# A change to a kernel

A Trainium2 kernel in Tile for eight cores. Each change is traced through the code before it is run; then its result is given, and at the end why.

## The inputs

From the reference program:

~~~python
kernel_name = 'mk_adj_preln_d1_adj_r2_c908dc'
_drawn_inputs = setup_float32
def setup_float32(seed: int=0):
    np.random.seed(seed)
    _w = jnp.asarray
    def _rec_inputs():
        import jax
        import jax.numpy as jnp
        _gk = jax.random.key(0)
        x = -8.776e-05 + 1 * jax.random.normal(jax.random.fold_in(_gk, 1), (10000, 128), jnp.float32)
        _a = jax.random.bernoulli(jax.random.fold_in(_gk, 2), 0.0002, (10000, 10000))
        _a = jnp.logical_or(_a, jnp.eye(10000, dtype=bool))
        _af = _a.astype(jnp.float32)
        _af = _af * jax.random.uniform(jax.random.fold_in(_gk, 3), (10000, 10000), jnp.float32, 0.05, 1)
        adj = _af
        return (x, adj)
    x, adj = _rec_inputs()
    def _L0_gnn_setup():
        import jax, jax.numpy as jnp
        import numpy as np
        N_USER = 10000
        N_ITEM = 10000
        HID = 128
        key = jax.random.key(0)
        k1, k2, k3, k4, k5, k6, k7 = jax.random.split(key, 7)
        scale = 1.0 / np.sqrt(HID)
        return {'user_feat': jax.random.normal(k1, (N_USER, HID), dtype=jnp.float32), 'item_feat': jax.random.normal(k2, (N_ITEM, HID), dtype=jnp.float32), 'adj': jax.random.uniform(k3, (N_USER, N_ITEM), dtype=jnp.float32), 'W_item': jax.random.uniform(k4, (HID, HID), dtype=jnp.float32, minval=-scale, maxval=scale), 'b_item': jax.random.uniform(k5, (HID,), dtype=jnp.float32, minval=-scale, maxval=scale), 'W_user': jax.random.uniform(k6, (HID, HID), dtype=jnp.float32, minval=-scale, maxval=scale), 'b_user': jax.random.uniform(k7, (HID,), dtype=jnp.float32, minval=-scale, maxval=scale)}
    _L0_gnn_all = _L0_gnn_setup()
    _L0_gnn_in = {k: v for k, v in _L0_gnn_all.items() if k in ('item_feat', 'W_item', 'b_item', 'W_user', 'b_user')}
    del _L0_gnn_all
    return {'x': x, 'adj': adj, 'L0_gnn_item_feat': _L0_gnn_in['item_feat'], 'L0_gnn_W_item': _L0_gnn_in['W_item'], 'L0_gnn_b_item': _L0_gnn_in['b_item'], 'L0_gnn_W_user': _L0_gnn_in['W_user'], 'L0_gnn_b_user': _L0_gnn_in['b_user']}
def setup_float32(seed=0):
    import zlib
    import numpy as np
    out = dict(_drawn_inputs(seed))
    spreads = {}
    factors = {}
    for name, (base, spread) in spreads.items():
        noise = np.random.default_rng([zlib.crc32(name.encode()), seed]).standard_normal(out[name].shape)
        drawn = base * np.exp(spread * noise) if base else spread * noise
        out[name] = jnp.asarray(drawn.astype(out[name].dtype))
    for name, factor in factors.items():
        out[name] = (out[name] * factor).astype(out[name].dtype)
    return out
def setup_inputs():
    return {k: jnp.asarray(v).astype(jnp.bfloat16) for k, v in setup_float32(0).items()}
~~~

## The kernel

This version passes the check below.

~~~python
from concourse import bass, mybir, masks
from concourse.libnrt import CoreAddress, get_dma_mask_from_physical
from concourse.replica_groups import logical_to_physical_core_id
BF = mybir.dt.bfloat16
F32 = mybir.dt.float32
U32 = mybir.dt.uint32
AF = mybir.ActivationFunctionType
OP = mybir.AluOpType
GROUP = [list(range(8))]
P = 128
R = 1250
NT = 10
NQ = 40
HQ = 20
def input_shard_spec():
    rows = (("core_a", "core_b", "hbm"), None)
    return {"adj": rows, "x": rows}
def peer(arm, rank):
    phys = logical_to_physical_core_id(arm.logical - arm.logical % 8 + rank, arm.node_id_4)
    to = CoreAddress.from_physical(phys)
    same = phys == arm.pa.phys
    return to, (0xFFFF if same else get_dma_mask_from_physical(arm.pa.phys, phys))
def kernel(tc, ins, outs):
    nc = tc.nc
    adj, x, out = ins["adj"], ins["x"], outs[0]
    feat = ins["L0_gnn_item_feat"]
    pid = nc.scalar.partition_id()
    q0 = nc.s_assert_within(nc.scalar.snap(5 * pid - (pid // 7)), 0, 34,
                            skip_runtime_bounds_check_because="partition_id is in range(8)")
    with (
        tc.sbuf_pool(name="const", bufs=1) as cp,
        tc.sbuf_pool(name="nat", bufs=6) as natp,
        tc.sbuf_pool(name="tr", bufs=6) as trp,
        tc.sbuf_pool(name="wk", bufs=2) as wk,
        tc.psum_pool(name="ps", bufs=2) as psp,
        tc.psum_pool(name="pso", bufs=3) as pso,
    ):
        fl = cp.tile([P, 12, P], BF, name="fl")
        nc.gpsimd.memset(fl[:, 10:12, :], 0.0)
        for a in range(4):
            src = feat[bass.ds(q0 * 64 + 2500 * a, 320), :].rearrange("(q c e) f -> c q (e f)", q=5, c=32, e=2)
            nc.scalar.dma_start(out=fl[32 * a:32 * a + 32, 0:10, :].rearrange("p (q e) f -> p q (e f)", e=2), in_=src)
        for a in range(4):
            nc.scalar.dma_start(
                out=fl[32 * a:32 * a + 2, 10:12, :].rearrange("p e f -> p (e f)"),
                in_=feat[2500 * a + 2496:2500 * a + 2500, :].rearrange("(c e) f -> c (e f)", e=2),
            )
        wi = cp.tile([P, P], BF, name="wi")
        wu = cp.tile([P, P], BF, name="wu")
        bias = cp.tile([P, 2, P], BF, name="bias")
        nc.gpsimd.memset(bias[:], 0.0)
        nc.sync.dma_start(out=wi[:], in_=ins["L0_gnn_W_item"][:, :])
        nc.sync.dma_start(out=wu[:], in_=ins["L0_gnn_W_user"][:, :])
        nc.sync.dma_start(out=bias[0:1, 0, :], in_=ins["L0_gnn_b_item"][:].rearrange("(o f) -> o f", o=1))
        nc.sync.dma_start(out=bias[0:1, 1, :], in_=ins["L0_gnn_b_user"][:].rearrange("(o f) -> o f", o=1))
        xs = cp.tile([P, NT, P], BF, name="xs")
        nc.gpsimd.memset(xs[:, 8:10, :], 0.0)
        ident = cp.tile([P, P], BF, name="ident")
        masks.make_identity(nc, ident[:])
        ones = cp.tile([P, P], BF, name="ones")
        nc.gpsimd.memset(ones[:], 0.0)
        nc.gpsimd.memset(ones[0:1, :], 1.0)
        tmask = cp.tile([P, 4, 32], BF, name="tmask")
        nc.gpsimd.memset(tmask[:], 0.0)
        nc.gpsimd.memset(tmask[0:1, :, 0:2], 1.0)
        eps = cp.tile([P, 1], F32, name="eps")
        nc.gpsimd.memset(eps[:], 1e-5)
        wT = cp.tile([P, 2, P], BF, name="wT")
        pw = psp.tile([P, 4, P], BF, name="ptr")
        nc.tensor.transpose(pw[:, 0, :], wi[:], ident[:])
        nc.tensor.transpose(pw[:, 1, :], wu[:], ident[:])
        nc.vector.tensor_copy(wT[:], pw[:, 0:2, :])
        hl = cp.tile([P, 12, P], BF, name="hl")
        fT = cp.tile([P, 12, P], BF, name="fT")
        for g in range(3):
            pt = psp.tile([P, 4, P], BF, name="ptr")
            for k in range(4):
                nc.tensor.transpose(pt[:, k, :], fl[:, 4 * g + k, :], ident[:])
            nc.vector.tensor_copy(fT[:, 4 * g:4 * g + 4, :], pt[:])
        for g in range(3):
            ph = psp.tile([P, 4, P], F32, name="ph")
            for k in range(4):
                u = 4 * g + k
                lb = tmask[:].rearrange("o a c -> o (a c)") if u >= 10 else ones[:]
                nc.tensor.matmul(ph[:, k, :], lhsT=lb, rhs=bias[:, 0, :], start=True, stop=False)
                nc.tensor.matmul(ph[:, k, :], lhsT=fT[:, u, :], rhs=wT[:, 0, :], start=False, stop=True)
            nc.scalar.copy(hl[:, 4 * g:4 * g + 4, :], ph[:])
        hs = cp.tile([P, 8, 10 * P], BF, name="hs")
        every = cp.tile([P, 7, 5, 2 * P], BF, name="every")
        osb = cp.tile([P, NT, P], BF, name="osb")
        def hblk(q, e):
            if q == 39:
                return hl[:, 10 + e, :]
            r, i = (q // 5, q % 5) if q < 35 else (7, q - 34)
            return hs[:, r, (2 * i + e) * P:(2 * i + e + 1) * P]
        with tc.collective(replica_groups=GROUP, shared_outs=[hs[:], every[:]], sems=6) as cc:
            for arm in tc.SwitchCoreId([mybir.EngineType.Pool], n=128):
                me = arm.logical % 8
                far_mask, near, far = 0, [], []
                src = hl[:, 0:10, :].rearrange("p u f -> p (u f)")
                for r in range(8):
                    to, m = peer(arm, r)
                    d = bass.Dst(hs[:, me, :], rid=to.rid, pnc=to.pnc, write_sem=cc.sems[0].sem)
                    if m == 0xFFFF:
                        near.append(d)
                    else:
                        far.append(d)
                        far_mask = m
                cc.remote_dma_fused([
                    bass.RemoteDMATransfer(dma_engine_mask=0xFFFF ^ far_mask, srcs=[src], dsts=near),
                    bass.RemoteDMATransfer(dma_engine_mask=far_mask, srcs=[src], dsts=far),
                ])
            cc.wait_inc(cc.sems[0], 64, acquire=[hs[:]])
            nc.sync.dma_start(out=xs[:, 0:8, :].rearrange("p (s e) f -> p s (e f)", e=2),
                              in_=x[0:1024, :].rearrange("(s p e) f -> p s (e f)", p=P, e=2))
            nc.sync.dma_start(out=xs[0:113, 8:10, :].rearrange("p e f -> p (e f)"),
                              in_=x[1024:1250, :].rearrange("(p e) f -> p (e f)", e=2))
            uT = cp.tile([P, NT, P], BF, name="uT")
            st = cp.tile([P, NT, 6], F32, name="st")
            mv = cp.tile([P, NT, 2], F32, name="mv")
            for t in range(NT):
                nc.vector.bn_stats(st[:, t, :], xs[:, t, :])
            for t in range(NT):
                nc.vector.bn_aggr(mv[:, t, :], st[:, t, :])
            rstd = cp.tile([P, NT], F32, name="rstd")
            nc.scalar.activation(rstd[:], mv[:, :, 1], AF.Sqrt, bias=eps[:], scale=1.0)
            nc.vector.reciprocal(rstd[:], rstd[:])
            un = cp.tile([P, NT, P], BF, name="un")
            for t in range(NT):
                nc.vector.tensor_scalar(un[:, t, :], xs[:, t, :], mv[:, t, 0:1], rstd[:, t:t + 1], OP.subtract, OP.mult)
            for t0 in range(0, NT, 4):
                n = min(4, NT - t0)
                pt = psp.tile([P, 4, P], BF, name="ptr")
                for k in range(n):
                    nc.tensor.transpose(pt[:, k, :], un[:, t0 + k, :], ident[:])
                nc.scalar.activation(uT[:, t0:t0 + n, :], pt[:, 0:n, :], AF.Relu)
            for t in range(NT):
                s, eo = t // 2, t % 2
                rows = adj[256 * s:256 * s + 256, :] if s < 4 else adj[1024:1250, :]
                rows = rows.rearrange("(m e) j -> e m j", e=2)[eo]
                po = pso.tile([P, P], F32, name="po")
                nc.tensor.matmul(po[:], lhsT=ones[:], rhs=bias[:, 1, :], start=True, stop=False)
                nc.tensor.matmul(po[:], lhsT=uT[:, t, :], rhs=wT[:, 1, :], start=False, stop=False)
                for hf in range(2):
                    nat = natp.tile([P, 4, 64 * HQ], BF, name="nat")
                    w = 1280 if hf == 0 else 1220
                    if hf == 1:
                        nc.gpsimd.memset(nat[:, :, 1220:1280], 0.0)
                    if s == 4:
                        nc.gpsimd.memset(nat[:, 3, 0:w], 0.0)
                    for a in range(4):
                        c0 = 2500 * a + 1280 * hf
                        nb = 4 if s < 4 else 3
                        nc.sync.dma_start(
                            out=nat[32 * a:32 * a + 32, 0:nb, 0:w],
                            in_=rows[0:32 * nb, c0:c0 + w].rearrange("(b r) j -> r b j", r=32))
                        if s == 4:
                            nc.sync.dma_start(out=nat[32 * a:32 * a + 17, 3, 0:w], in_=rows[96:113, c0:c0 + w])
                    tr = trp.tile([P, HQ, 4, 64], BF, name="tr")
                    nc.vector.transpose(
                        tr[:].bitcast(U32).rearrange("p q b r -> p b q r"),
                        nat[:].bitcast(U32).rearrange("p b (q r) -> p b q r", r=32))
                    for ql in range(HQ):
                        q = hf * HQ + ql
                        trv = tr[:, ql, :, :].rearrange("p b (r e) -> p (b r) e", e=2)
                        for e in range(2):
                            nc.tensor.matmul(po[:], lhsT=trv[:, :, e], rhs=hblk(q, e), start=False,
                                             stop=(q == NQ - 1 and e == 1))
                rl = wk.tile([P, P], F32, name="rl")
                nc.scalar.activation(rl[:], po[:], AF.Relu)
                nc.gpsimd.tensor_tensor(osb[:, t, :], rl[:], xs[:, t, :], OP.add)
                if eo == 1:
                    sem = cc.sems[1 + s]
                    for arm in tc.SwitchCoreId([mybir.EngineType.Pool], n=128):
                        me = arm.logical % 8
                        if me == 0:
                            total = sum(bin(peer(arm, r)[1]).count("1") for r in range(1, 8))
                            cc.wait_inc(sem, total, acquire=[every[:, :, s, :]])
                        else:
                            to, m = peer(arm, 0)
                            cc.remote_dma(every[:, me - 1, s, :], osb[:, t - 1:t + 1, :].rearrange("p e f -> p (e f)"),
                                          remote_sem=sem, pid=to.pnc, routing_id=to.rid, dma_engine_mask=m)
                    n = P if s < 4 else 113
                    nr = 2 * n
                    r0 = 256 * s
                    nc.scalar.dma_start(
                        out=out[r0:r0 + nr, :].rearrange("(p e) f -> p (e f)", e=2),
                        in_=osb[0:n, t - 1:t + 1, :].rearrange("p e f -> p (e f)"), cond=pid < 1)
                    dst = out[R:, :].rearrange("(k i) f -> i k f", k=7)[r0:r0 + nr]
                    nc.scalar.dma_start(
                        out=dst.rearrange("(p e) k f -> p k (e f)", e=2),
                        in_=every[0:n, :, s, :], cond=pid < 1)
~~~

## The check

Each version is built for the chip and then run in the instruction-level simulator with its race detector on. The run must end, and the outputs must be finite and agree with the reference within bounds. A version can fail by a data race, a semaphore race, a deadlock, NaN or inf, wrong values, a read of memory that it has not written, or a refusal by the build. The simulator fills memory that was never written with NaN and refuses most reads of bytes that still belong to an earlier tile. Tile gives a tile its slot at its first write; tiles of one tag take their slots in the order in which the code first writes them, while other ready work may be reordered; a deadlock over slots is found when the kernel is built.

## Change 1, to the kernel above

~~~diff
--- before.py
+++ after.py
@@ -10,11 +10,11 @@
 P = 128
 R = 1250
 NT = 10
-NQ = 40
-HQ = 20
+NNAT = 8
+LAST_SPLIT = [(20, 30), (30, 36), (36, 40)]
 def input_shard_spec():
     rows = (("core_a", "core_b", "hbm"), None)
-    return {"adj": rows, "x": rows}
+    return {"adj": rows, "x": rows, "L0_gnn_item_feat": (("core_b", "hbm"), None)}
 def peer(arm, rank):
     phys = logical_to_physical_core_id(arm.logical - arm.logical % 8 + rank, arm.node_id_4)
     to = CoreAddress.from_physical(phys)
@@ -25,168 +25,177 @@
     adj, x, out = ins["adj"], ins["x"], outs[0]
     feat = ins["L0_gnn_item_feat"]
     pid = nc.scalar.partition_id()
-    q0 = nc.s_assert_within(nc.scalar.snap(5 * pid - (pid // 7)), 0, 34,
-                            skip_runtime_bounds_check_because="partition_id is in range(8)")
     with (
         tc.sbuf_pool(name="const", bufs=1) as cp,
-        tc.sbuf_pool(name="nat", bufs=6) as natp,
         tc.sbuf_pool(name="tr", bufs=6) as trp,
-        tc.sbuf_pool(name="wk", bufs=2) as wk,
         tc.psum_pool(name="ps", bufs=2) as psp,
         tc.psum_pool(name="pso", bufs=3) as pso,
     ):
-        fl = cp.tile([P, 12, P], BF, name="fl")
-        nc.gpsimd.memset(fl[:, 10:12, :], 0.0)
-        for a in range(4):
-            src = feat[bass.ds(q0 * 64 + 2500 * a, 320), :].rearrange("(q c e) f -> c q (e f)", q=5, c=32, e=2)
-            nc.scalar.dma_start(out=fl[32 * a:32 * a + 32, 0:10, :].rearrange("p (q e) f -> p q (e f)", e=2), in_=src)
-        for a in range(4):
-            nc.scalar.dma_start(
-                out=fl[32 * a:32 * a + 2, 10:12, :].rearrange("p e f -> p (e f)"),
-                in_=feat[2500 * a + 2496:2500 * a + 2500, :].rearrange("(c e) f -> c (e f)", e=2),
-            )
+        fl = cp.tile([P, 10, 2 * P], BF, name="fl")
         wi = cp.tile([P, P], BF, name="wi")
         wu = cp.tile([P, P], BF, name="wu")
         bias = cp.tile([P, 2, P], BF, name="bias")
-        nc.gpsimd.memset(bias[:], 0.0)
+        ident = cp.tile([P, P], BF, name="ident")
+        ones = cp.tile([P, P], BF, name="ones")
+        eps = cp.tile([P, 1], F32, name="eps")
+        xs = cp.tile([P, NT, P], BF, name="xs")
+        nat = [cp.tile([P, 4, 1280], BF, name=f"nat{i}") for i in range(NNAT)]
         nc.sync.dma_start(out=wi[:], in_=ins["L0_gnn_W_item"][:, :])
-        nc.sync.dma_start(out=wu[:], in_=ins["L0_gnn_W_user"][:, :])
-        nc.sync.dma_start(out=bias[0:1, 0, :], in_=ins["L0_gnn_b_item"][:].rearrange("(o f) -> o f", o=1))
-        nc.sync.dma_start(out=bias[0:1, 1, :], in_=ins["L0_gnn_b_user"][:].rearrange("(o f) -> o f", o=1))
-        xs = cp.tile([P, NT, P], BF, name="xs")
-        nc.gpsimd.memset(xs[:, 8:10, :], 0.0)
-        ident = cp.tile([P, P], BF, name="ident")
+        nc.sync.dma_start(out=fl[:, 0:9, :], in_=feat[0:2304, :].rearrange("(q p e) f -> p q (e f)", p=P, e=2))
         masks.make_identity(nc, ident[:])
-        ones = cp.tile([P, P], BF, name="ones")
-        nc.gpsimd.memset(ones[:], 0.0)
-        nc.gpsimd.memset(ones[0:1, :], 1.0)
-        tmask = cp.tile([P, 4, 32], BF, name="tmask")
-        nc.gpsimd.memset(tmask[:], 0.0)
-        nc.gpsimd.memset(tmask[0:1, :, 0:2], 1.0)
-        eps = cp.tile([P, 1], F32, name="eps")
-        nc.gpsimd.memset(eps[:], 1e-5)
+        nc.vector.memset(fl[96:128, 9, :], 0.0)
+        nc.vector.memset(bias[:], 0.0)
+        nc.vector.memset(ones[:], 0.0)
+        nc.vector.memset(ones[0:1, :], 1.0)
+        nc.vector.memset(eps[:], 1e-5)
+        nc.vector.memset(xs[:, 8:10, :], 0.0)
+        nc.sync.dma_start(out=fl[0:98, 9, :], in_=feat[2304:2500, :].rearrange("(p e) f -> p (e f)", e=2))
+        nc.scalar.dma_start(out=bias[0:1, 0, :], in_=ins["L0_gnn_b_item"][:].rearrange("(o f) -> o f", o=1))
+        nc.scalar.dma_start(out=bias[0:1, 1, :], in_=ins["L0_gnn_b_user"][:].rearrange("(o f) -> o f", o=1))
+        nc.scalar.dma_start(out=wu[:], in_=ins["L0_gnn_W_user"][:, :])
+        nc.scalar.dma_start(out=xs[:, 0:8, :].rearrange("p (s e) f -> p s (e f)", e=2),
+                            in_=x[0:1024, :].rearrange("(s p e) f -> p s (e f)", p=P, e=2))
+        nc.scalar.dma_start(out=xs[0:113, 8:10, :].rearrange("p e f -> p (e f)"),
+                            in_=x[1024:1250, :].rearrange("(p e) f -> p (e f)", e=2))
+        for i in range(1, NNAT, 2):
+            nc.gpsimd.memset(nat[i][:, :, 1220:1280], 0.0)
         wT = cp.tile([P, 2, P], BF, name="wT")
         pw = psp.tile([P, 4, P], BF, name="ptr")
         nc.tensor.transpose(pw[:, 0, :], wi[:], ident[:])
-        nc.tensor.transpose(pw[:, 1, :], wu[:], ident[:])
-        nc.vector.tensor_copy(wT[:], pw[:, 0:2, :])
-        hl = cp.tile([P, 12, P], BF, name="hl")
-        fT = cp.tile([P, 12, P], BF, name="fT")
-        for g in range(3):
+        nc.scalar.copy(wT[:, 0, :], pw[:, 0, :])
+        hl = cp.tile([P, 20, P], BF, name="hl")
+        fT = cp.tile([P, 20, P], BF, name="fT")
+        flv = fl[:].rearrange("p q (e f) -> p (q e) f", e=2)
+        for g in range(5):
             pt = psp.tile([P, 4, P], BF, name="ptr")
             for k in range(4):
-                nc.tensor.transpose(pt[:, k, :], fl[:, 4 * g + k, :], ident[:])
+                nc.tensor.transpose(pt[:, k, :], flv[:, 4 * g + k, :], ident[:])
             nc.vector.tensor_copy(fT[:, 4 * g:4 * g + 4, :], pt[:])
-        for g in range(3):
+        for g in range(5):
             ph = psp.tile([P, 4, P], F32, name="ph")
             for k in range(4):
                 u = 4 * g + k
-                lb = tmask[:].rearrange("o a c -> o (a c)") if u >= 10 else ones[:]
-                nc.tensor.matmul(ph[:, k, :], lhsT=lb, rhs=bias[:, 0, :], start=True, stop=False)
+                nc.tensor.matmul(ph[:, k, :], lhsT=ones[:], rhs=bias[:, 0, :], start=True, stop=False)
                 nc.tensor.matmul(ph[:, k, :], lhsT=fT[:, u, :], rhs=wT[:, 0, :], start=False, stop=True)
             nc.scalar.copy(hl[:, 4 * g:4 * g + 4, :], ph[:])
-        hs = cp.tile([P, 8, 10 * P], BF, name="hs")
+        hs = cp.tile([P, 4, 20 * P], BF, name="hs")
         every = cp.tile([P, 7, 5, 2 * P], BF, name="every")
         osb = cp.tile([P, NT, P], BF, name="osb")
-        def hblk(q, e):
-            if q == 39:
-                return hl[:, 10 + e, :]
-            r, i = (q // 5, q % 5) if q < 35 else (7, q - 34)
-            return hs[:, r, (2 * i + e) * P:(2 * i + e + 1) * P]
-        with tc.collective(replica_groups=GROUP, shared_outs=[hs[:], every[:]], sems=6) as cc:
-            for arm in tc.SwitchCoreId([mybir.EngineType.Pool], n=128):
-                me = arm.logical % 8
-                far_mask, near, far = 0, [], []
-                src = hl[:, 0:10, :].rearrange("p u f -> p (u f)")
-                for r in range(8):
-                    to, m = peer(arm, r)
-                    d = bass.Dst(hs[:, me, :], rid=to.rid, pnc=to.pnc, write_sem=cc.sems[0].sem)
-                    if m == 0xFFFF:
-                        near.append(d)
-                    else:
-                        far.append(d)
-                        far_mask = m
-                cc.remote_dma_fused([
-                    bass.RemoteDMATransfer(dma_engine_mask=0xFFFF ^ far_mask, srcs=[src], dsts=near),
-                    bass.RemoteDMATransfer(dma_engine_mask=far_mask, srcs=[src], dsts=far),
-                ])
-            cc.wait_inc(cc.sems[0], 64, acquire=[hs[:]])
-            nc.sync.dma_start(out=xs[:, 0:8, :].rearrange("p (s e) f -> p s (e f)", e=2),
-                              in_=x[0:1024, :].rearrange("(s p e) f -> p s (e f)", p=P, e=2))
-            nc.sync.dma_start(out=xs[0:113, 8:10, :].rearrange("p e f -> p (e f)"),
-                              in_=x[1024:1250, :].rearrange("(p e) f -> p (e f)", e=2))
-            uT = cp.tile([P, NT, P], BF, name="uT")
-            st = cp.tile([P, NT, 6], F32, name="st")
-            mv = cp.tile([P, NT, 2], F32, name="mv")
+        uT = cp.tile([P, NT, P], BF, name="uT")
+        un = cp.tile([P, NT, P], BF, name="un")
+        st = cp.tile([P, NT, 6], F32, name="st")
+        mv = cp.tile([P, NT, 2], F32, name="mv")
+        rstd = cp.tile([P, NT], F32, name="rstd")
+        def user_branch():
             for t in range(NT):
                 nc.vector.bn_stats(st[:, t, :], xs[:, t, :])
             for t in range(NT):
                 nc.vector.bn_aggr(mv[:, t, :], st[:, t, :])
-            rstd = cp.tile([P, NT], F32, name="rstd")
             nc.scalar.activation(rstd[:], mv[:, :, 1], AF.Sqrt, bias=eps[:], scale=1.0)
             nc.vector.reciprocal(rstd[:], rstd[:])
-            un = cp.tile([P, NT, P], BF, name="un")
-            for t in range(NT):
-                nc.vector.tensor_scalar(un[:, t, :], xs[:, t, :], mv[:, t, 0:1], rstd[:, t:t + 1], OP.subtract, OP.mult)
+            for t in range(NT):
+                nc.vector.tensor_scalar(un[:, t, :], xs[:, t, :], mv[:, t, 0:1], rstd[:, t:t + 1],
+                                        OP.subtract, OP.mult)
+        def user_transposes():
+            pw = psp.tile([P, 4, P], BF, name="ptr")
+            nc.tensor.transpose(pw[:, 0, :], wu[:], ident[:])
+            nc.scalar.copy(wT[:, 1, :], pw[:, 0, :])
             for t0 in range(0, NT, 4):
                 n = min(4, NT - t0)
                 pt = psp.tile([P, 4, P], BF, name="ptr")
                 for k in range(n):
                     nc.tensor.transpose(pt[:, k, :], un[:, t0 + k, :], ident[:])
                 nc.scalar.activation(uT[:, t0:t0 + n, :], pt[:, 0:n, :], AF.Relu)
-            for t in range(NT):
-                s, eo = t // 2, t % 2
-                rows = adj[256 * s:256 * s + 256, :] if s < 4 else adj[1024:1250, :]
-                rows = rows.rearrange("(m e) j -> e m j", e=2)[eo]
-                po = pso.tile([P, P], F32, name="po")
-                nc.tensor.matmul(po[:], lhsT=ones[:], rhs=bias[:, 1, :], start=True, stop=False)
+        def hblk(q, e):
+            o = (2 * (q // 4) + e) * P
+            return hs[:, q % 4, o:o + P]
+        pos = {}
+        def load(t, hf):
+            s, eo = t // 2, t % 2
+            rows = adj[256 * s:256 * s + 256, :] if s < 4 else adj[1024:1250, :]
+            rows = rows.rearrange("(m e) j -> e m j", e=2)[eo]
+            n = nat[(2 * t + hf) % NNAT]
+            tr = trp.tile([P, 20, 4, 64], BF, name="tr")
+            parts = LAST_SPLIT if (t == NT - 1 and hf == 1) else [(20 * hf, 20 * hf + 20)]
+            for qa, qb in parts:
+                la = 64 * (qa - 20 * hf)
+                w = min(64 * qb, 2500) - 64 * qa
+                for a in range(4):
+                    c0 = 2500 * a + 64 * qa
+                    nb = 4 if s < 4 else 3
+                    nc.sync.dma_start(
+                        out=n[32 * a:32 * a + 32, 0:nb, la:la + w],
+                        in_=rows[0:32 * nb, c0:c0 + w].rearrange("(b r) j -> r b j", r=32))
+                    if s == 4:
+                        nc.sync.dma_start(out=n[32 * a:32 * a + 17, 3, la:la + w], in_=rows[96:113, c0:c0 + w])
+                ql = qa - 20 * hf
+                nq = qb - qa
+                nc.vector.transpose(
+                    tr[:, ql:ql + nq].bitcast(U32).rearrange("p q b r -> p b q r"),
+                    n[:, :, la:la + 64 * nq].bitcast(U32).rearrange("p b (q r) -> p b q r", r=32))
+            return tr
+        def mms(t, hf, tr):
+            if hf == 0:
+                pos[t] = pso.tile([P, P], F32, name="po")
+            po = pos[t]
+            for ql in range(20):
+                q = hf * 20 + ql
+                trv = tr[:, ql, :, :].rearrange("p b (r e) -> p (b r) e", e=2)
+                for e in range(2):
+                    nc.tensor.matmul(po[:], lhsT=trv[:, :, e], rhs=hblk(q, e), start=(q == 0 and e == 0), stop=False)
+            if hf == 1:
                 nc.tensor.matmul(po[:], lhsT=uT[:, t, :], rhs=wT[:, 1, :], start=False, stop=False)
-                for hf in range(2):
-                    nat = natp.tile([P, 4, 64 * HQ], BF, name="nat")
-                    w = 1280 if hf == 0 else 1220
-                    if hf == 1:
-                        nc.gpsimd.memset(nat[:, :, 1220:1280], 0.0)
-                    if s == 4:
-                        nc.gpsimd.memset(nat[:, 3, 0:w], 0.0)
-                    for a in range(4):
-                        c0 = 2500 * a + 1280 * hf
-                        nb = 4 if s < 4 else 3
-                        nc.sync.dma_start(
-                            out=nat[32 * a:32 * a + 32, 0:nb, 0:w],
-                            in_=rows[0:32 * nb, c0:c0 + w].rearrange("(b r) j -> r b j", r=32))
-                        if s == 4:
-                            nc.sync.dma_start(out=nat[32 * a:32 * a + 17, 3, 0:w], in_=rows[96:113, c0:c0 + w])
-                    tr = trp.tile([P, HQ, 4, 64], BF, name="tr")
-                    nc.vector.transpose(
-                        tr[:].bitcast(U32).rearrange("p q b r -> p b q r"),
-                        nat[:].bitcast(U32).rearrange("p b (q r) -> p b q r", r=32))
-                    for ql in range(HQ):
-                        q = hf * HQ + ql
-                        trv = tr[:, ql, :, :].rearrange("p b (r e) -> p (b r) e", e=2)
-                        for e in range(2):
-                            nc.tensor.matmul(po[:], lhsT=trv[:, :, e], rhs=hblk(q, e), start=False,
-                                             stop=(q == NQ - 1 and e == 1))
-                rl = wk.tile([P, P], F32, name="rl")
-                nc.scalar.activation(rl[:], po[:], AF.Relu)
-                nc.gpsimd.tensor_tensor(osb[:, t, :], rl[:], xs[:, t, :], OP.add)
-                if eo == 1:
-                    sem = cc.sems[1 + s]
-                    for arm in tc.SwitchCoreId([mybir.EngineType.Pool], n=128):
-                        me = arm.logical % 8
-                        if me == 0:
-                            total = sum(bin(peer(arm, r)[1]).count("1") for r in range(1, 8))
-                            cc.wait_inc(sem, total, acquire=[every[:, :, s, :]])
-                        else:
-                            to, m = peer(arm, 0)
-                            cc.remote_dma(every[:, me - 1, s, :], osb[:, t - 1:t + 1, :].rearrange("p e f -> p (e f)"),
-                                          remote_sem=sem, pid=to.pnc, routing_id=to.rid, dma_engine_mask=m)
-                    n = P if s < 4 else 113
-                    nr = 2 * n
-                    r0 = 256 * s
-                    nc.scalar.dma_start(
-                        out=out[r0:r0 + nr, :].rearrange("(p e) f -> p (e f)", e=2),
-                        in_=osb[0:n, t - 1:t + 1, :].rearrange("p e f -> p (e f)"), cond=pid < 1)
-                    dst = out[R:, :].rearrange("(k i) f -> i k f", k=7)[r0:r0 + nr]
-                    nc.scalar.dma_start(
-                        out=dst.rearrange("(p e) k f -> p k (e f)", e=2),
-                        in_=every[0:n, :, s, :], cond=pid < 1)
+                nc.tensor.matmul(po[:], lhsT=ones[:], rhs=bias[:, 1, :], start=False, stop=True)
+        with tc.collective(replica_groups=GROUP, shared_outs=[hs[:], every[:]], sems=6) as cc:
+            for arm in tc.SwitchCoreId([mybir.EngineType.Pool], n=128):
+                me = arm.logical % 8
+                k = me % 4
+                xf = []
+                for i in range(4):
+                    dsts = []
+                    for r in range(me - k, me - k + 4):
+                        to, m = peer(arm, r)
+                        assert m == 0xFFFF
+                        dsts.append(bass.Dst(hs[32 * k:32 * k + 32, i, :], rid=to.rid, pnc=to.pnc,
+                                             write_sem=cc.sems[0].sem))
+                    src = hl[32 * i:32 * i + 32, :, :].rearrange("p u f -> p (u f)")
+                    xf.append(bass.RemoteDMATransfer(dma_engine_mask=0xF << (4 * i), srcs=[src], dsts=dsts))
+                cc.remote_dma_fused(xf)
+            cc.wait_inc(cc.sems[0], 64, acquire=[hs[:]])
+            def epi(t):
+                nc.vector.scalar_tensor_tensor(osb[:, t, :], pos.pop(t)[:], 0.0, xs[:, t, :], OP.max, OP.add)
+                if t % 2 == 0:
+                    return
+                s = t // 2
+                sem = cc.sems[1 + s]
+                for arm in tc.SwitchCoreId([mybir.EngineType.Pool], n=128):
+                    me = arm.logical % 8
+                    if me == 0:
+                        total = sum(bin(peer(arm, r)[1]).count("1") for r in range(1, 8))
+                        cc.wait_inc(sem, total, acquire=[every[:, :, s, :]])
+                    else:
+                        to, m = peer(arm, 0)
+                        cc.remote_dma(every[:, me - 1, s, :], osb[:, t - 1:t + 1, :].rearrange("p e f -> p (e f)"),
+                                      remote_sem=sem, pid=to.pnc, routing_id=to.rid, dma_engine_mask=m)
+                n = P if s < 4 else 113
+                nr = 2 * n
+                r0 = 256 * s
+                nc.scalar.dma_start(
+                    out=out[r0:r0 + nr, :].rearrange("(p e) f -> p (e f)", e=2),
+                    in_=osb[0:n, t - 1:t + 1, :].rearrange("p e f -> p (e f)"), cond=pid < 1)
+                dst = out[R:, :].rearrange("(k i) f -> i k f", k=7)[r0:r0 + nr]
+                nc.scalar.dma_start(
+                    out=dst.rearrange("(p e) k f -> p k (e f)", e=2),
+                    in_=every[0:n, :, s, :], cond=pid < 1)
+            for t in range(NT):
+                tr = load(t, 0)
+                if t == 1:
+                    user_transposes()
+                mms(t, 0, tr)
+                tr = load(t, 1)
+                if t == 0:
+                    user_branch()
+                if t > 0:
+                    epi(t - 1)
+                mms(t, 1, tr)
+            epi(NT - 1)
~~~

### Trace

1. The hunks in order.
- Constants: `NQ`/`HQ` go, `NNAT = 8` and `LAST_SPLIT` come. `input_shard_spec` now shards `L0_gnn_item_feat` over `("core_b", "hbm")`.
- `q0`, the `nat` and `wk` pools and `tmask` go. `fl` becomes [128,10,256], and `nat` becomes eight `cp` tiles. Several memsets move to VectorE and some loads to the scalar queue.
- `wT` halves are written separately. `hl` and `fT` grow to 20 blocks, and `hs` becomes [128,4,2560].
- The LayerNorm branch splits into `user_branch()` and `user_transposes()`. The adjacency work splits into `load` and `mms`.
- The exchange covers four peers in four transfers on `cc.sems[0]`.
- The epilogue becomes one VectorE `scalar_tensor_tensor`. A new driver loop orders all of this.

2. Feature shard and layout. Four shards of 10000 rows give 2500 rows per core. `fl[:, 0:9, :]` takes rows 0..2303 as row = 256q' + 2p + e. With p = 32i + c this is 64(4q' + i) + 2c + e, so column block q = 4q' + i. Do `hblk` and the exchange agree? Sender k puts `hl[32 * i:32 * i + 32, :, :]` (32 x 2560) into `hs[32 * k:32 * k + 32, i, :]`. `hblk` reads `hs[:, q % 4, o:o + P]` with o = (2(q//4) + e)·128. At q=0 that is slot 0, offset 0; at q=21 slot 1, block 10+e; at q=39 slot 3, block 18+e. The transposed adjacency has item 2500a + 64q + 2c + e on partition 32a + c, which is the same item, given that the shard index equals `me % 4` (axis order core_a, core_b, hbm). The layout closes.

3. Tail of `fl`. Rows 2304..2499 number 196, which is 98 partitions in `fl[0:98, 9, :]`. `nc.vector.memset(fl[96:128, 9, :], 0.0)` comes before that DMA in the code, and the overlap on partitions 96 and 97 is a tracked write-after-write. Partitions 98..127 are zero, so their `hl` equals the bias. Does that bias leak now that `tmask` is gone? Those items meet adjacency columns 1220..1279 of a second half, zeroed by `nc.gpsimd.memset(nat[i][:, :, 1220:1280], 0.0)` for odd i. The index (2t+hf) % 8 is odd exactly when hf=1, and the loads stop at 1220. Zero times a finite value is zero. No leak.

4. Semaphore 0. Masks `0xF << (4 * i)` have four bits each and are disjoint. Each receiver gets 4 senders x 4 transfers x 4 engines = 64, matching `cc.wait_inc(cc.sems[0], 64, ...)`. In the former code it was 8 senders x 8 engines, also 64. `assert m == 0xFFFF` needs the four ranks of a group to be near each other; the mask function is not printed. The former code's 8+8 engine split with near and far lists is consistent with four near peers, but that is not proof. Sems 1 to 5 keep their former counts.

5. `nat` reuse and the last tiles. For t=8 and 9, `n` is nat 0..3, last filled at t=4 and 5. Partitions 32a+17..32a+31 of block 3 keep old adjacency values of the same tile, which are finite. They reach only output rows 113..127, and the stores take `osb[0:n]` with n=113. `LAST_SPLIT` gives la/w of 0/640, 640/384 and 1024/196, ending at 1220; the transposes cover 640+384+256 = 1280 columns. This closes.

6. Space. `cp` without `nat`: fl 5120, wi+wu 512, bias 512, ident+ones 512, eps 32, xs 2560, wT 512, hl 5120, fT 5120, hs 20480, every 17920, osb+uT+un 7680, st/mv/rstd about 416, total 66496. `nat` is 8 x 10240 = 81920 and `tr` 6 x 10240 = 61440. The sum is 209856 bytes. The Trainium skill's SBUF page gives about 208 KiB usable, 212992 bytes, so about 3136 bytes remain. It fits, narrowly. PSUM: ptr 2 + ph 2 + po 3 = 7 of 8 banks.

7. Epilogue operands. `scalar_tensor_tensor(osb[:, t, :], pos.pop(t)[:], 0.0, xs[:, t, :], OP.max, OP.add)` has one PSUM input and one SBUF input, both starting at partition 0. The PSUM page allows one PSUM tensor input. At most two `po` tiles are live against three slots. Legal.

8. Accumulation. `start=(q == 0 and e == 0)` is the first matmul of each `po`, and the last is the bias matmul with `stop=True`. The user matmul has moved from before the halves into `if hf == 1:`, after them. One group occupies one bank, so flags are sound.

9. Who writes the user operands before their first read? The moved read is `nc.tensor.matmul(po[:], lhsT=uT[:, t, :], rhs=wT[:, 1, :], start=False, stop=False)`. The only writer of `uT` is `nc.scalar.activation(uT[:, t0:t0 + n, :], pt[:, 0:n, :], AF.Relu)`, and the only writer of `wT[:, 1, :]` is `nc.scalar.copy(wT[:, 1, :], pw[:, 0, :])`. Both sit in `user_transposes()`. At top level only `wT[:, 0, :]` is written.

10. The driver by hand.
- t=0: `load(0, 0)`; `if t == 1` is false; `mms(0, 0, tr)`; `load(0, 1)`; `user_branch()` writes `st`, `mv`, `rstd` and `un` only; `epi` is skipped; `mms(0, 1, tr)` runs its 40 matmuls and then, since hf is 1, reads `uT[:, 0, :]` and `wT[:, 1, :]`.
- t=1: `load(1, 0)`, then `user_transposes()` writes both for the first time.
- t=5 and t=9 read bytes written long before.

So the t=0 read precedes every write of those bytes in the code.

11. Could reordering rescue it? Dependencies follow traced order: a read traced before a write makes the later write wait for the read (WAR), not the reverse. Moreover `uT` gets its slot at its first write, which lies at t=1, so the t=0 matmul reads a tile with no written contents. `wT` has a slot, but half 1 is unwritten. If the run got past that, NaN fill would flow into the matmul.

12. Weighing. The unwritten read at `mms(0, 1, tr)` is certain on every schedule. The near-peer assertion and the 3 KiB of SBUF headroom are only possible faults. The forecast is a read of never-written memory: `uT` and `wT[:, 1, :]` are consumed at t=0 while `user_transposes()` is called only at t=1. NaN is the alternative form of the same fault, should the read itself not be refused.

Verdict before the run: it reads memory that it has not written, or goes out of bounds (chance of passing: 3 in 100).

### Result

The version read memory that it had not written, or went out of bounds.

~~~text
concourse.bass_interp.WorkerFailure: Worker process crashed during simulation: 1 (exit code 1), 2 (exit code 1), 5 (exit code 1), 6 (exit code 1), 7 (exit code 1), 8 (exit code 1)
Worker 1 raised RuntimeError: Attempt to read data for sbuf tensor uT_235 (id: 28) accessed memory that's uninitialized
(The other workers' errors are in this exception's `raised`, and on stderr.)
~~~

## Trying a fix

Steps 9 to 11 found this fault. The uninitialized tensor `uT_235` that worker 1 names is the `uT` read by `mms(0, 1, tr)` before `user_transposes()` runs at t=1. That call must follow `user_branch()` at t=0; this also writes `wT[:, 1, :]` in time.

~~~diff
--- before.py
+++ after.py
@@ -190,10 +190,9 @@
             for t in range(NT):
                 tr = load(t, 0)
-                if t == 1:
-                    user_transposes()
                 mms(t, 0, tr)
                 tr = load(t, 1)
                 if t == 0:
                     user_branch()
+                    user_transposes()
                 if t > 0:
                     epi(t - 1)
~~~

`un`, then `uT` and both halves of `wT`, are now written before the first user matmul. The `ptr` tiles use two banks apart from the open `po` group, so 7 of 8 banks remain enough, and SBUF space is unchanged. Left open are faults the first one hid: wrong values from the four-core exchange, and the feature shard order. The trace's arithmetic on both closes, so a pass is likely. Chance of passing: 84 in 100.

The patched version passed the check.

The pass confirms that `uT[:, 0, :]` and `wT[:, 1, :]` are now written before `mms(0, 1, tr)` reads them. The patch cures the fault. It gives up the place that the change chose for the user transposes: in the code they now stand before the second half of t=0. The printed lines show no other such early read.

## Why change 1 failed

The deciding rule is Tile's: dependencies follow the order in which the code issues accesses, so a write issued later is held behind the earlier read and cannot supply it.

In the kernel before the change, the `uT` activations and the full copy into `wT[:]` stood ahead of the whole row loop, which protected the first row tile.

The fault would be real on a chip too: the matmul would take leftover SBUF bytes, giving wrong rows for t=0. No chip run is shown.

The trace in hindsight. Steps 9 to 11 decided it: the sole writer of `uT`, the t=0 trip, and the direction of the dependency. Step 6's sum recounts to 66496 + 81920 + 61440 = 209856 bytes, with about 3,000 left of about 208 KiB.

The patched version keeps the near-peer assertion, the count of 64 and the same tiles, so its pass settles the doubts on the mask and on space for this build. Step 4 had rested the near-peer mask on an unprinted function, and step 2 took the shard index to equal `me % 4`; the pass supports both. Step 12's alternative of NaN did not occur, as the read itself was refused.

To carry over. When setup work is moved into helper functions called from a software-pipelined loop, run the first trip by hand and check that every helper's writes are issued before the first read of each tile, including a read moved to the end of an accumulation group.
